# A change to a kernel

A Trainium2 kernel in raw Bass. Each change is traced through the code before it is run; then its result is given, and at the end why.

## The inputs

From the reference program:

~~~python
kernel_name = 'mk_audio_tower_d1_tok_audfeat1024_r4_b59509'
~~~

The reference program's inputs, by name, type and shape:

~~~text
x: float32 [64, 1, 750]
L0_tok_w1: float32 [32, 1, 15]
L0_tok_b1: float32 [32]
L0_tok_w2: float32 [64, 32, 7]
L0_tok_b2: float32 [64]
L0_tok_w3: float32 [256, 64, 9]
L0_tok_b3: float32 [256]
L0_tok_w4: float32 [256, 8, 3]
L0_tok_b4: float32 [256]
L0_tok_w5: float32 [256, 256, 1]
L0_tok_b5: float32 [256]
L0_tok_rope_freqs: float32 [8]
L0_tok_norm_w: float32 [256]
L0_attn_w_qkv: float32 [256, 3072]
L0_attn_w_out: float32 [1024, 256]
L0_attn_b_out: float32 [256]
L0_attn_ln_gamma: float32 [256]
L0_attn_ln_beta: float32 [256]
L0_ffn_Wg: float32 [256, 8]
L0_ffn_W1: float32 [8, 256, 512]
L0_ffn_W2: float32 [8, 512, 256]
~~~

## The kernel

This version passes the check below. Parts that the changes do not touch are left out, as marked.

~~~python
from contextlib import ExitStack
import concourse.bass as bass
from concourse import mybir
F32 = mybir.dt.float32
F32R = mybir.dt.float32r
BF16 = mybir.dt.bfloat16
ALU = mybir.AluOpType
ACT = mybir.ActivationFunctionType
AX = mybir.AxisListType
P = 128
CLIPS = 64
FRAMES = 5
DIM = 256
KC = DIM // P
HEADS, HEAD_DIM = 32, 32
INNER = HEADS * HEAD_DIM
HC = INNER // P
EXPERTS, HIDDEN = 8, 512
HK = HIDDEN // P
Q4 = 4
GROUP_CLIPS = 6
GT = GROUP_CLIPS * FRAMES
GROUPS = -(-CLIPS // GROUP_CLIPS)
STACKS = -(-GROUPS // Q4)
SLOTS = STACKS * P
TOK = GROUPS * GT
FULL_GROUPS = CLIPS // GROUP_CLIPS
REST_CLIPS = CLIPS - FULL_GROUPS * GROUP_CLIPS
C1, K1, S1, PAD1 = 32, 15, 8, 7
PER = 4
PAIR = 2
WINDOW = S1 * (PAIR - 1) + K1
L1 = 94
BLOCKS = 25
SETS = 4
SET = -(-BLOCKS // SETS)
# ... lines 37 to 39 left out
PAIRS = (K3 + 1) // 2
H2_COLS = (PAD3 + L2) // 2 + 1
PARITIES = 2
BANK = 512
C2_PAIRS = ((0, 3), (3, 6), (6, 10), (10, 12))
CONV2_BANK = (4, 5, 6, 0)
CONV5_BANK = (0, 1, 7)
PAIR_COUNT = HC // 2
UNITS = STACKS * PAIR_COUNT
DEPTH = 3
SCOLS = 2 * GT
PROJ_BANK = 4
PROJ_BANKS = 2
OUT_BANK = (6, 7, 5)
TURN_BANK = (4, 4, 5)
ORDER = ((0, 0), (0, 1), (0, 2), (1, 0), (1, 1), (1, 2), (2, 0), (2, 1), (3, 0), (3, 1), (2, 2), (3, 2))
UP_BANK = (1, 2, 3, 0)
ACC_BANK = (4, 5)
SHARE_BANK = (6, 7)
FINAL_BANK = (1, 2, 3)
REAL = CLIPS * FRAMES
TILE = GT * Q4
AHEAD = 2
WARM = (6, 1, 11, 3, 3, 5)
RAW_SLOTS, SPLIT_SLOTS = 4, 3
ECOLS = KC * HIDDEN + HK * DIM
PIECES = 4
PIECE = ECOLS // PIECES
SCALE = float(HEAD_DIM) ** -0.5
PI = 3.14159265358979
TWO_PI_HI, TWO_PI_MID, TWO_PI_LO = 6.28125, 1.9353071693331003e-03, 1.025271e-11
ROUNDER = 12582912.0
LN_EPS, RMS_EPS, ATT_EPS, TOP_EPS = 1e-5, 1e-8, 1e-6, 1e-8
COL_B1, COL_B2, COL_B3, COL_B4, COL_FRAME, COL_FREQ, COL_PHASE, COL_SIGN, SMALL = 0, 1, 2, 4, 6, 7, 39, 71, 103
ROW_NORM, ROW_BOUT, ROW_GAMMA, ROW_BETA, ROW_B5, ROWS = range(6)
def unit_of(u):
    p, s = ORDER[u]
    return s, p, min(Q4, GROUPS - Q4 * s)
def build(nc, xw, small, w2, w3, w45, rows, consts, w_qkv, w_out, W1, W2, out):
    with ExitStack() as ctx:
        def sb(name, shape, dt=F32, life=ctx):
            return life.enter_context(nc.sbuf_tensor(name, shape, dt))
        def sem(name):
            return ctx.enter_context(nc.semaphore(name))
# ... lines 84 to 133 left out
        ropa = sb("ropa", [P, STACKS, DIM])
# ... lines 135 to 141 left out
        stats = sb("stats", [P, STACKS, 6])
        mv = sb("mv", [P, 3, STACKS, 2])
# ... lines 144 to 165 left out
        out_s = x5
        acc_s = ropa[:].rearrange("p s d -> p (s d)")[:, 0:KC * REAL].rearrange("p (k t) -> p k t", k=KC)
        ps = ctx.enter_context(nc.psum_tensor("ps", [P, 8, BANK], F32))
# ... lines 169 to 186 left out
        root = [sem(f"root{i}") for i in range(4)]
        stat_ready = [None] + [sem(f"stat_ready{i}") for i in range(1, 4)]
        mv_ready = [None] + [sem(f"mv_ready{i}") for i in range(1, 4)]
        h_ready = sem("h_ready")
# ... lines 191 to 196 left out
        pv_mm, att_high, att_low, att_zero = sem("pv_mm"), sem("att_high"), sem("att_low"), sem("att_zero")
        out_mm, out_read, hb_ready = sem("out_mm"), sem("out_read"), sem("hb_ready")
        raw_high, raw_low = sem("raw_high"), sem("raw_low")
        gate_mm, g_step, g_exp, den_ready = sem("gate_mm"), sem("g_step"), sem("g_exp"), sem("den_ready")
        up_mm, relu_done, sq_done = sem("up_mm"), sem("relu_done"), sem("sq_done")
        hid_high, hid_low = sem("hid_high"), sem("hid_low")
        relu_out, down_mm = sem("relu_out"), sem("down_mm")
        sel_ready, root_ready, root_split = sem("sel_ready"), sem("root_ready"), sem("root_split")
        root_turned, spread_ready = sem("root_turned"), sem("spread_ready")
        spread_mm, share_out = sem("spread_mm"), sem("share_out")
        acc_out, final_mm, final_dve, final_act = sem("acc_out"), sem("final_mm"), sem("final_dve"), sem("final_act")
        stored, stored_act = sem("stored"), sem("stored_act")
        def v(s, *halves):
            return ("project", [("v", s, half) for half in halves])
        def qk(p, first=0, end=4):
            return ("project", [(kind, hc) for hc in (2 * p, 2 * p + 1) for kind in "qk"][first:end])
        before_units = [v(0, 0), ("turn 1", 1), v(0, 1), v(1, 0), ("turn 1", 2), v(1, 1), qk(0)]
        fill_a = {0: [v(2, 0)], 1: [qk(1, 0, 1)], 2: [qk(1, 2, 3)], 3: [qk(2, 1, 2)], 4: [qk(2, 3, 4)], 5: [qk(3, 1, 2)],
                  6: [qk(3, 3, 4), ("out", 0)], 7: [("out", 2), ("out", 3)], 8: [("out", 5)], 9: [("out", 7)],
                  10: [("out", 8)], 11: [("out", 9)]}
        fill_b = {0: [v(2, 1)], 1: [qk(1, 1, 2)], 2: [qk(1, 3, 4), qk(2, 0, 1)], 3: [qk(2, 2, 3)], 4: [qk(3, 0, 1)],
                  5: [qk(3, 2, 3)], 6: [("out", 1)], 7: [("out", 4)], 8: [("out", 6)], 9: [], 10: [], 11: [("out", 10)]}
        plan = before_units + [it for u in range(UNITS) for it in (*fill_a[u], *fill_b[u])]
        first_unit = [ORDER.index((0, s)) for s in range(STACKS)]
        last_unit = [ORDER.index((PAIR_COUNT - 1, s)) for s in range(STACKS)]
        items = [it for what, some in plan if what == "project" for it in some]
        item_at = {it: i for i, it in enumerate(items)}
        piece_order = [4, 5, 0, 2, 1, 3]
        def piece_of(it):
            if it[0] == "v":
                return 4 + it[2]
            return (0 if it[0] == "q" else 2) + it[1] // 4
        split_after = {0: [], 1: [(0, 0)], 2: [(0, 1)], 3: [(0, 2)], 4: [(0, 3)], 5: [], 6: [(1, 0), (1, 1), (2, 1)],
                       7: [(2, 0), (1, 3), (3, 1)], 8: [(1, 2), (3, 0)], 9: [], 10: [], 11: []}
        late_first = {2: (2, 2), 3: (2, 3), 5: (4, 0), 6: (4, 1)}
        late_after = {e: [] for e in range(EXPERTS)}
        late_after[0] = [(3, 2), (3, 3)]
        for e in range(1, EXPERTS - 1):
            if e + 1 >= SPLIT_SLOTS:
                late_after[e] += [(e + 2, 2), (e + 2, 3)]
            if e + 3 < EXPERTS:
                late_after[e] += [(e + 4, 0), (e + 4, 1)]
        def late_with(n):
            some, m = late_after[n // HK], n % HK + len(late_after[n // HK]) - HK
            return some[m:m + 1] if m >= 0 else []
        split_order = [it for some in (*split_after.values(), late_first.values(), *late_after.values()) for it in some]
        def for_pool(j, piece):
            return j > SPLIT_SLOTS or (j >= 1 and piece % 2 == 1) or (j >= 2 and piece >= PIECES // 2)
# ... lines 245 to 247 left out
        def down_done(e):
            return KC * (e + 1)
        def moving(x, kc, first=0, end=GROUPS):
            return x[:, kc, :].rearrange("p (g t) -> p g t", t=32)[:, first:end, 0:GT]
        def compact(x, s):
            groups = min(Q4, GROUPS - Q4 * s)
            return x[:, :, GT * Q4 * s:GT * (Q4 * s + groups)].rearrange("p k (g t) -> p k g t", t=GT)
        def turned_ps(n, s, bank):
            src = ps[:, bank, 0:KC * P].rearrange("p (k i) -> p k i", k=KC)
            if n == 0:
                return src
            return src.rearrange("p k (g t) -> p k g t", t=32)[:, :, 0:min(Q4, GROUPS - Q4 * s), 0:GT]
        def turned_to(x, n, s):
            return x[:, :, P * s:P * (s + 1)] if n == 0 else compact(x, s)
        def up_at(n):
            return ps[:, UP_BANK[n % HK], 0:REAL]
        def share_ps(e):
            return ps[:, SHARE_BANK[e % 2], 0:REAL]
        def square_at(n):
            return up_at(n) if n >= AHEAD * HK else relu[:, n, :]
        def parts_ready(pe, e, part):
            for piece in (2 * part, 2 * part + 1):
                pe.wait_ge(raw_high, high_at[e + 1, piece])
                pe.wait_ge(raw_low_pool if for_pool(e + 1, piece) else raw_low, low_at[e + 1, piece])
        def pads(x):
            g = x.rearrange("p n (g t) -> p n g t", t=32)
            return g[:, :, 0:GROUPS, GT:], g[:, :, GROUPS, :]
        def product(pe, dst, pairs, start=True, stop=True):
            for i, ((w_hi, w_lo), (x_hi, x_lo)) in enumerate(pairs):
                pe.matmul(dst, w_hi, x_hi, start=(start and i == 0), stop=False)
                pe.matmul(dst, w_hi, x_lo, start=False, stop=False)
                last = pe.matmul(dst, w_lo, x_hi, start=False, stop=(stop and i == len(pairs) - 1))
            return last
        def att_copy(dst, u):
            s, p, quads = unit_of(u)
            d = dst[:, 2 * p:2 * p + 2, P * s:P * (s + 1)].rearrange("p c (q i) -> p q c i", q=Q4)
            a = ps[:, 0:Q4, 0:SCOLS].rearrange("p q (c t) -> p q c t", t=GT)
            return d[:, 0:quads, :, 0:GT], a[:, 0:quads]
# ... lines 286 to 288 left out
        def _(sp):
# ... lines 290 to 296 left out
            def load_qkv(some):
                for i in some:
                    a = slice(BANK * i, BANK * (i + 1))
                    sp.dma_start(qkv_raw[:, :, a], qkv_v[:, :, a]).then_inc(ld_qkv[i], 16)
# ... lines 301 to 325 left out
            for i in (0, 2):
                sp.wait_ge(final_dve, i // 2 + 1)
                n = min(P, REAL - P * i)
                sp.dma_start(out_rows[P * i:P * i + n, :], out_s[0:n, i, :]).then_inc(stored, 16)
            sp.wait_ge(stored, 32)
            sp.wait_ge(stored_act, 16)
        @block.tensor
        def _(pe):
            def keep_warm(n, bank, columns=BANK):
                for _ in range(n):
                    pe.matmul(ps[:, bank, 0:columns], zeros[:, 0:P], zeros[:, 0:columns], start=True, stop=True)
# ... lines 337 to 348 left out
            def bias(s):
                pe.matmul(ps[:, CONV5_BANK[s], 0:DIM], ones_s[:], b5_s[:], start=True, stop=False)
# ... lines 351 to 390 left out
            for s in range(STACKS):
# ... lines 392 to 394 left out
                mm.then_inc(conv5_mm, 1)
            def turn(n, s, bank):
                pe.wait_ge(xn_ready, STACKS * n + s + 1)
                for k in range(KC):
                    mm = pe.transpose(ps[:, bank, P * k:P * (k + 1)], xn[:, s, P * k:P * (k + 1)], ident_s)
                mm.then_inc(xT_mm, 1)
            def split_ready(n):
                pe.wait_ge(xT_high, n)
                pe.wait_ge(xT_low, n)
# ... lines 404 to 448 left out
            def pv(u):
                s, p, quads = unit_of(u)
                pe.wait_ge(s_turn, u + 1)
                if p == 0:
                    pe.wait_ge(proj_out, item_at[("v", s, 1)] + 1)
                pe.wait_ge(s_shift, min(u + 2, UNITS))
                if u == UNITS - 1:
                    pe.wait_ge(att_high, u)
                    pe.wait_ge(att_low, u)
                for hcl in range(2):
                    for b in range(Q4):
                        head = 4 * (2 * p + hcl) + b
                        for q in range(quads):
                            mm = pe.matmul(ps[32 * b:32 * b + 32, q, GT * hcl:GT * (hcl + 1)],
                                           v_s[32 * q:32 * q + GT, s, 32 * head:32 * head + 32],
                                           probT[32 * q:32 * q + GT, u % DEPTH, 2 * b + hcl, 0:GT],
                                           start=True, stop=True)
                mm.then_inc(pv_mm, 1)
            def out_project(u):
                s, p, quads = unit_of(u)
                dst = ps[:, OUT_BANK[s], 0:DIM]
                if u == first_unit[s]:
                    if s == 0:
                        pe.wait_ge(raw_high, PIECES)
                        pe.wait_ge(raw_low, PIECES)
                        pe.wait_ge(ld_rows, 16)
                    elif s == STACKS - 1:
                        pe.wait_ge(proj_out, len(items))
                    pe.matmul(dst, ones_s[:], rows_s[0:1, ROW_BOUT, :], start=True, stop=False)
                pe.wait_ge(att_high, u + 1)
                pe.wait_ge(att_low, u + 1)
                a = slice(P * s, P * (s + 1))
                mm = product(pe, dst, [((att_hi[:, hc, a], att_lo[:, hc, a]), (wout_hi[:, hc, :], wout_lo[:, hc, :]))
                                       for hc in (2 * p, 2 * p + 1)], start=False, stop=(u == last_unit[s]))
                if u == last_unit[s]:
                    mm.then_inc(out_mm, 1)
            pe.wait_ge(ld_consts, 16)
            keep_warm(WARM[2], 6)
            turn(0, 0, 0)
            keep_warm(WARM[3], 6)
            split_ready(1)
            def fill(steps):
                for what, arg in steps:
                    if what == "turn 1":
                        turn(0, arg, arg)
                    elif what == "out":
                        out_project(arg)
                    else:
                        if arg[0][0] == "v":
                            split_ready(arg[0][1] + 1)
                        else:
                            split_ready(STACKS)
                        project(arg)
            fill(before_units)
            for u in range(UNITS):
                scores(u)
                fill(fill_a[u])
                if u >= 1:
                    pv(u - 1)
                fill(fill_b[u])
            pv(UNITS - 1)
            out_project(UNITS - 1)
            turn(1, 0, TURN_BANK[0])
            keep_warm(WARM[4], 0)
            split_ready(STACKS + 1)
            turn(1, 1, TURN_BANK[1])
            def up(e, some=range(HK), first=0, end=REAL):
                parts_ready(pe, e, 0)
                slot = e % SPLIT_SLOTS
                for m in some:
                    n = HK * e + m
                    if HK <= n <= AHEAD * HK + HK - 1:
                        pe.wait_ge(relu_out, n - HK + 1)
                    elif n >= HK:
                        pe.wait_ge(hid_low, n - HK + 1)
                    pairs = []
                    for k in range(KC):
                        at = k * HIDDEN + P * m
                        pairs.append(((exp_hi[:, slot, at:at + P], exp_lo[:, slot, at:at + P]),
                                      (xT_hi[:, k, first:end], xT_lo[:, k, first:end])))
                    mm = product(pe, ps[:, UP_BANK[m], first:end], pairs)
                    if end == REAL:
                        mm.then_inc(up_mm, 1)
            def gate(s):
                a = slice(TILE * s, TILE * (s + 1))
                product(pe, ps[0:TILE, SHARE_BANK[0], EXPERTS * s:EXPERTS * (s + 1)],
                        [((xT_hi[:, k, a], xT_lo[:, k, a]), (gate_hi[:, k, :], gate_lo[:, k, :]))
                         for k in range(KC)]).then_inc(gate_mm, 1)
            def turn_roots():
                pe.wait_ge(root_split, 2)
                for s in range(STACKS):
                    mm = pe.transpose(ps[0:2 * EXPERTS, SHARE_BANK[1], TILE * s:TILE * (s + 1)],
                                      croot_rl[0:TILE, s, :].bitcast(F32), ident_s[0:TILE, 0:TILE])
                mm.then_inc(root_turned, 1)
            def spread(e):
                pe.wait_ge(spread_ready, 1)
                if e == 0:
                    pe.wait_ge(sel_ready, 1)
                if 2 <= e < 2 + AHEAD:
                    pe.wait_ge(relu_done, HK * (e - 1))
                elif e >= 2:
                    pe.wait_ge(share_out, e - 2 - AHEAD + 1)
                pe.matmul(share_ps(e), sel_s[:, e, :], spread_in[:, 0:REAL], start=True, stop=True).then_inc(spread_mm, 1)
            def down(e, m, some=range(HK)):
                if m == 0:
                    parts_ready(pe, e, 1)
                slot = e % SPLIT_SLOTS
                for k in some:
# ... lines 557 to 560 left out
                    w_hi, w_lo = exp_hi[:, slot, at:at + P], exp_lo[:, slot, at:at + P]
                    x_hi, x_lo = hid_hi[:, n % (2 * HK), 0:REAL], hid_lo[:, n % (2 * HK), 0:REAL]
                    dst = ps[:, ACC_BANK[m], 0:REAL]
                    pe.matmul(dst, w_hi, x_hi, start=False, stop=False)
                    pe.matmul(dst, w_hi, x_lo, start=False, stop=False)
# ... lines 566 to 569 left out
            def add_residual():
                pe.wait_ge(h_ready, 2 * STACKS)
                for m in range(KC):
                    pe.matmul(ps[:, ACC_BANK[m], 0:REAL], zeros[:, 0:P], zeros[:, 0:REAL], start=True, stop=False)
                    for s in range(STACKS):
                        real = min(GT * Q4, REAL - GT * Q4 * s)
                        whole = real // GT
                        at = GT * Q4 * s
                        pe.matmul(ps[:, ACC_BANK[m], at:at + GT * whole], h[:, s, P * m:P * (m + 1)],
                                  ident_s.rearrange("p (g t) -> p g t", t=32)[:, 0:whole, 0:GT],
                                  start=False, stop=False, skip_group_check=True)
                        if real % GT:
                            pe.matmul(ps[:, ACC_BANK[m], at + GT * whole:at + real], h[:, s, P * m:P * (m + 1)],
                                      ident_s[:, 32 * whole:32 * whole + real % GT], start=False, stop=False,
                                      skip_group_check=True)
            def turn_out(m):
                pe.wait_ge(acc_out, m + 1)
                for i in range(STACKS):
                    n = min(P, REAL - P * i)
                    mm = pe.transpose(ps[0:n, FINAL_BANK[i], P * m:P * (m + 1)], acc_s[:, m, P * i:P * i + n], ident_s)
                    if m == KC - 1:
                        mm.then_inc(final_mm, 1)
            keep_warm(WARM[5], 0)
            pe.wait_ge(gate_split, 2)
            gate(0)
            split_ready(STACKS + 2)
            gate(1)
            pe.wait_ge(out_read, STACKS)
            turn(1, 2, TURN_BANK[2])
            up(0, range(0, 2), 0, 2 * TILE)
            split_ready(STACKS + 3)
            gate(2)
            up(0, range(0, 2), 2 * TILE, REAL)
            up(0, range(2, HK))
            up(1, range(0, 2))
            turn_roots()
            up(1, range(2, HK))
            add_residual()
            spread(0)
            spread(1)
            up(2)
            down(0, 0)
            down(0, 1)
            spread(2)
            for e in range(1, EXPERTS - 1):
                down(e, 0)
                down(e, 1)
                if e + 2 < EXPERTS:
                    spread(e + 2)
                    up(e + 2)
            down(EXPERTS - 1, 0)
            down(EXPERTS - 1, 1, range(0, 2))
# ... lines 622 to 625 left out
        def _(act):
# ... lines 627 to 632 left out
            for r in range(SETS):
# ... lines 634 to 636 left out
                if r == 0:
                    lo, edge = CLIPS, (slice(96, P), 0)
                elif r == SETS - 1:
                    hi, edge = n - CLIPS, (slice(0, 32), n - CLIPS)
                if edge:
# ... lines 642 to 673 left out
            def scaled(s):
                act.wait_ge(root[0], s + 1)
                act.wait_ge(rope_y, s + 1)
                act.activation(h[:, s, :], ropa[:, s, :], ACT.Copy, scale=rstd[:, 0, s:s + 1]).then_inc(h_ready, 1)
            def turned(n, s, bank):
                act.wait_ge(xT_mm, STACKS * n + s + 1)
                act.activation(turned_to(xT_hi, n, s), turned_ps(n, s, bank), ACT.Copy).then_inc(xT_high, 1)
            def copy_out(some):
                for it in some:
                    i = item_at[it]
                    act.wait_ge(proj_mm, i + 1)
                    bank = PROJ_BANK + i % PROJ_BANKS
                    if it[0] == "v":
                        dst, src = v_s[:, it[1], BANK * it[2]:BANK * (it[2] + 1)], ps[:, bank, :]
                    else:
                        dst, src = (qT if it[0] == "q" else kT)[:, it[1], :], ps[:, bank, 0:TOK]
                    act.activation(dst, src, ACT.Copy).then_inc(proj_out, 1)
            def exponentials(u):
                act.wait_ge(s_shift, u + 1)
                e = prob[:, u % DEPTH, :, 0:GT]
                act.activation(e, e, ACT.Exp, scale=SCALE).then_inc(s_exp, 1)
            def attended(u):
                act.wait_ge(pv_mm, u + 1)
                if u == 0:
                    act.wait_ge(att_zero, 1)
                dst, src = att_copy(att_hi, u)
                act.activation(dst, src, ACT.Copy).then_inc(att_high, 1)
            def split(j, piece):
                act.wait_ge(ld_raw[j % RAW_SLOTS], 32 * (j // RAW_SLOTS + 1))
                if j >= 1:
                    if j <= SPLIT_SLOTS:
                        act.wait_ge(proj_mm, len(items))
                    elif piece < PIECES // 2:
                        act.wait_ge(up_mm, HK * (j - SPLIT_SLOTS))
                    else:
                        act.wait_ge(down_mm, down_done(j - SPLIT_SLOTS - 1))
                a = slice(PIECE * piece, PIECE * (piece + 1))
                dst = wout_hi[:].rearrange("p k d -> p (k d)") if j == 0 else exp_hi[:, (j - 1) % SPLIT_SLOTS, :]
                act.activation(dst[:, a], raw[:, j % RAW_SLOTS, a], ACT.Copy).then_inc(raw_high, 1)
            def follow(steps):
                for what, arg in steps:
                    if what == "project":
                        copy_out(arg)
                    elif what == "turn 1":
                        turned(0, arg, arg)
# ... lines 719 to 751 left out
            for m in range(KC):
                act.wait_ge(down_mm, down_done(EXPERTS - 1) - KC + m + 1)
                act.activation(acc_s[:, m, :], ps[:, ACC_BANK[m], 0:REAL], ACT.Copy).then_inc(acc_out, 1)
            act.wait_ge(final_mm, 2)
            act.activation(out_s[:, 1, :], ps[:, FINAL_BANK[1], 0:DIM], ACT.Copy).then_inc(final_act, 1)
            act.wait_ge(final_act, 1)
            act.dma_start(out_rows[P:2 * P, :], out_s[:, 1, :]).then_inc(stored_act, 16)
        @block.gpsimd
        def _(pool):
# ... lines 761 to 770 left out
            def inverse_root(kind, s, src, scale, eps):
                pool.tensor_scalar(var[:, kind, s:s + 1], src, scale, eps, ALU.mult, ALU.add).then_inc(rstd_var, 1)
                n_root[0] += 1
                pool.wait_ge(rstd_var, n_root[0])
                pool.tensor_tensor(rstd[:, kind, s:s + 1], var[:, kind, s:s + 1], power[:, 0:1], ALU.pow)\
                    .then_inc(root[kind], 1)
            def rms_root(s):
                inverse_root(0, s, ssq[:, s:s + 1], 1.0 / DIM, RMS_EPS)
            def joint_root(s):
                pool.wait_ge(squares, s + 1)
                pool.tensor_scalar(ssq[:, STACKS + s:STACKS + s + 1], ssq[:, s:s + 1], LN_EPS / DIM, LN_EPS * RMS_EPS,
                                   ALU.mult, ALU.add).then_inc(eps_ready, 1)
                pool.wait_ge(mv_ready[1], s + 1)
                pool.wait_ge(eps_ready, s + 1)
                pool.tensor_tensor(var[:, 1, s:s + 1], mv[:, 0, s, 1:2], ssq[:, STACKS + s:STACKS + s + 1], ALU.add)\
                    .then_inc(rstd_var, 1)
                n_root[0] += 1
                pool.wait_ge(rstd_var, n_root[0])
                pool.tensor_tensor(rstd[:, 1, s:s + 1], var[:, 1, s:s + 1], power[:, 0:1], ALU.pow).then_inc(root[1], 1)
            def ln_root(kind, s):
                pool.wait_ge(mv_ready[kind], s + 1)
                inverse_root(kind, s, mv[:, kind - 1, s, 1:2], 1.0, ATT_EPS if kind == 2 else LN_EPS)
            for s in range(STACKS):
                joint_root(s)
# ... lines 795 to 811 left out
            def normed(u):
                pool.wait_ge(s_inv, u + 1)
                e = prob[:, u % DEPTH, :, 0:GT]
                pool.tensor_tensor(e, e, ssum[:, u % DEPTH, :, None].broadcast_to([P, Q4 * 2, GT]), ALU.mult)\
                    .then_inc(s_norm, 1)
            def split(j, piece):
                a = slice(PIECE * piece, PIECE * (piece + 1))
                slot = (j - 1) % SPLIT_SLOTS
                pool.wait_ge(raw_high, high_at[j, piece])
                pool.tensor_tensor(exp_lo[:, slot, a], raw[:, j % RAW_SLOTS, a], exp_hi[:, slot, a].bitcast(F32),
                                   ALU.subtract).then_inc(raw_low_pool, 1)
            for u in range(UNITS):
                normed(u)
                if u >= 1:
                    for j, piece in split_after[u - 1]:
                        if for_pool(j, piece):
                            split(j, piece)
                if u == last_unit[0] + 2:
                    ln_root(2, 0)
            ln_root(3, 0)
            ln_root(2, 1)
            ln_root(2, 2)
            ln_root(3, 1)
            ln_root(3, 2)
            pool.wait_ge(den_ready, 1)
            pool.tensor_tensor(gden[0:TILE, 1, :], gden[0:TILE, 0, :], power[0:TILE, 0:1].broadcast_to([TILE, STACKS]), ALU.pow)\
                .then_inc(root_ready, 1)
            for j, piece in late_first.values():
                split(j, piece)
            for e in range(EXPERTS):
                for j, piece in late_after[e]:
                    split(j, piece)
        @block.vector
        def _(dve):
            dve.memset(zeros[:], 0.0).then_inc(zeros_ready, 1)
# ... lines 847 to 854 left out
            def angle_step(ins):
                n_angle[0] += 1
                ins.then_inc(angle, 1)
                dve.wait_ge(angle, n_angle[0])
# ... lines 859 to 869 left out
            def round_qkv(n):
                a = slice(BANK * piece_order[n], BANK * (piece_order[n] + 1))
                dve.wait_ge(ld_qkv[piece_order[n]], 16)
                dve.tensor_copy(qkv_hi[:, :, a], qkv_raw[:, :, a]).then_inc(qkv_high, 1)
            def rest_qkv(n):
                a = slice(BANK * piece_order[n], BANK * (piece_order[n] + 1))
                dve.wait_ge(qkv_high, n + 1)
                dve.tensor_tensor(qkv_lo[:, :, a], qkv_raw[:, :, a], qkv_hi[:, :, a].bitcast(F32), ALU.subtract)\
                   .then_inc(qkv_low, 1)
# ... lines 879 to 893 left out
            def rope_products(s):
                dve.wait_ge(conv5_act, s + 1)
                if s == 0:
                    dve.wait_ge(table_n, 2)
                dve.tensor_tensor(ropa[:, s, :], x5[:, s, :], cos_n, ALU.mult).then_inc(rope_part, 1)
                x, b, sn = (v[:].rearrange("p (h d) -> p h d", d=16) for v in (x5[:, s, :], ropb[:, s, :], sin_n))
                for i in range(2):
                    dve.tensor_tensor(b[:, :, i::2], x[:, :, 1 - i::2], sn[:, :, i::2], ALU.mult).then_inc(rope_part, 1)
            def rope_sum(s):
                dve.wait_ge(rope_part, 3 * (s + 1))
                dve.tensor_tensor(ropa[:, s, :], ropa[:, s, :], ropb[:, s, :], ALU.add).then_inc(rope_y, 1)
            def moments(kind, s, src, ready, count):
                dve.wait_ge(ready, count)
                dve.bn_stats(stats[:, s, :], src[:, s, :]).then_inc(stat_ready[kind], 1)
                dve.wait_ge(stat_ready[kind], s + 1)
                dve.bn_aggr(mv[:, kind - 1, s, :], stats[:, s, :]).then_inc(mv_ready[kind], 1)
            def normalize(kind, s):
                src = ropa if kind == 1 else h
                dve.wait_ge(root[kind], s + 1)
                dve.wait_ge(mv_ready[kind], s + 1)
                dve.tensor_scalar(xn[:, s, :], src[:, s, :], mv[:, kind - 1, s, 0:1], rstd[:, kind, s:s + 1],
                                  ALU.subtract, ALU.mult).then_inc(xn_ready, 1)
            def turned(n, s, bank):
                dve.wait_ge(xT_high, STACKS * n + s + 1)
                dve.tensor_tensor(turned_to(xT_lo, n, s), turned_ps(n, s, bank), turned_to(xT_hi, n, s).bitcast(F32),
                                  ALU.subtract).then_inc(xT_low, 1)
# ... lines 920 to 939 left out
            def top(u):
                dve.wait_ge(score_mm, u + 1)
                src = ps[:, 0:Q4, 0:SCOLS].rearrange("p b (c t) -> p b c t", t=GT)
                dve.tensor_reduce(smax[:, u % DEPTH].rearrange("p (b c) -> p b c", b=Q4), src, AX.X, ALU.max).then_inc(s_max, 1)
            def shift(u):
                dve.wait_ge(s_max, u + 1)
                if u == 0:
                    dve.wait_ge(prob_zero, 1)
                if u >= DEPTH:
                    dve.wait_ge(s_turn, u - DEPTH + 1)
                src = ps[:, 0:Q4, 0:SCOLS].rearrange("p b (c t) -> p b c t", t=GT)
                m = smax[:, u % DEPTH].rearrange("p (b c) -> p b c", b=Q4)
                dst = prob[:, u % DEPTH].rearrange("p (b c) t -> p b c t", b=Q4)[:, :, :, 0:GT]
                dve.tensor_tensor(dst, src, m[:, :, :, None].broadcast_to([P, Q4, 2, GT]), ALU.subtract).then_inc(s_shift, 1)
            def sums(u):
                dve.wait_ge(s_exp, u + 1)
                dve.tensor_reduce(ssum[:, u % DEPTH], prob[:, u % DEPTH, :, 0:GT], AX.X, ALU.add).then_inc(s_sum, 1)
            def inverse(u):
                dve.wait_ge(s_sum, u + 1)
                dve.reciprocal(ssum[:, u % DEPTH], ssum[:, u % DEPTH]).then_inc(s_inv, 1)
            def turn_probs(u):
                dve.wait_ge(s_norm, u + 1)
                if u >= DEPTH:
                    dve.wait_ge(pv_mm, u - DEPTH + 1)
                dve.transpose(probT[:, u % DEPTH].rearrange("p c t -> p (c t)"),
                              prob[:, u % DEPTH].rearrange("p c t -> p (c t)")).then_inc(s_turn, 1)
            def attended(u):
                dve.wait_ge(att_high, u + 1)
                (dst, src), (hi, _) = att_copy(att_lo, u), att_copy(att_hi, u)
                dve.tensor_tensor(dst, src, hi.bitcast(F32), ALU.subtract).then_inc(att_low, 1)
            def split(j, piece):
                dve.wait_ge(raw_high, high_at[j, piece])
                a = slice(PIECE * piece, PIECE * (piece + 1))
                if j == 0:
                    dst, hi = wout_lo[:].rearrange("p k d -> p (k d)"), wout_hi[:].rearrange("p k d -> p (k d)")
                else:
                    dst, hi = exp_lo[:, (j - 1) % SPLIT_SLOTS, :], exp_hi[:, (j - 1) % SPLIT_SLOTS, :]
                dve.tensor_tensor(dst[:, a], raw[:, j % RAW_SLOTS, a], hi[:, a].bitcast(F32), ALU.subtract)\
                   .then_inc(raw_low, 1)
            def centred(s):
                if s == 0:
                    dve.wait_ge(ld_rows, 16)
                out_s = ps[:, OUT_BANK[s], 0:DIM]
                dve.wait_ge(out_mm, s + 1)
                dve.bn_stats(stats[:, s, :], out_s).then_inc(stat_ready[2], 1)
                dve.wait_ge(stat_ready[2], s + 1)
                dve.bn_aggr(mv[:, 1, s, :], stats[:, s, :]).then_inc(mv_ready[2], 1)
                dve.wait_ge(mv_ready[2], s + 1)
                dve.scalar_tensor_tensor(out=ropa[:, s, :], in0=out_s, scalar=mv[:, 1, s, 0:1],
                                         in1=rows_s[:, ROW_GAMMA, :], op0=ALU.subtract, op1=ALU.mult).then_inc(out_read, 1)
            def residual(s):
                dve.wait_ge(out_read, s + 1)
                dve.wait_ge(root[2], s + 1)
                dve.wait_ge(hb_ready, s + 1)
                dve.scalar_tensor_tensor(out=h[:, s, :], in0=ropa[:, s, :], scalar=rstd[:, 2, s:s + 1],
                                         in1=hb[:, s, :], op0=ALU.mult, op1=ALU.add).then_inc(h_ready, 1)
                moments(3, s, h, h_ready, STACKS + s + 1)
            for u in range(UNITS):
                top(u)
                shift(u)
                if u >= 1:
                    for j, piece in split_after[u - 1]:
                        if not for_pool(j, piece):
                            split(j, piece)
                sums(u)
                inverse(u)
                if u >= 1:
                    attended(u - 1)
                if u == UNITS - 2:
                    centred(0)
                elif u == UNITS - 1:
                    residual(0)
                turn_probs(u)
            centred(1)
            attended(UNITS - 1)
            normalize(3, 0)
            centred(2)
            residual(1)
            turned(1, 0, TURN_BANK[0])
            residual(2)
            normalize(3, 1)
            normalize(3, 2)
            turned(1, 1, TURN_BANK[1])
            turned(1, 2, TURN_BANK[2])
            def gate():
                n_gate = [0]
                def step(ins):
                    n_gate[0] += 1
                    ins.then_inc(g_step, 1)
                    dve.wait_ge(g_step, n_gate[0])
                def wide(x):
                    return x[0:TILE, :, None].broadcast_to([TILE, STACKS, EXPERTS])
                logits = ps[0:TILE, SHARE_BANK[0], 0:STACKS * EXPERTS].rearrange("p (s e) -> p s e", s=STACKS)
                exps = gprob[0:TILE, :, 0:EXPERTS]
                dve.wait_ge(gate_mm, STACKS)
                step(dve.tensor_reduce(gmax[0:TILE], logits, AX.X, ALU.max))
                step(dve.tensor_tensor(logit[0:TILE], logits, wide(gmax), ALU.subtract))
                dve.wait_ge(g_exp, 1)
                for s in range(STACKS):
                    dve.max(gtop[0:TILE, s, :], gprob[0:TILE, s, 0:EXPERTS])
                step(dve.tensor_reduce(gsum[0:TILE], exps, AX.X, ALU.add))
                step(dve.scalar_tensor_tensor(out=gden[0:TILE, 1, :], in0=gsum[0:TILE], scalar=TOP_EPS,
                                              in1=gtop[0:TILE, :, 0], op0=ALU.mult, op1=ALU.add))
                dve.tensor_tensor(gden[0:TILE, 0, :], gden[0:TILE, 1, :], gtop[0:TILE, :, 1], ALU.add).then_inc(den_ready, 1)
                step(dve.tensor_copy(gfind[0:TILE, :, 0:2], gtop[0:TILE, :, 0:2]))
                for s in range(STACKS - 1):
                    dve.match_replace(gleft[0:TILE, s, :], gfind[0:TILE, s, :], gprob[0:TILE, s, :], -2.0)
                step(dve.match_replace(gleft[0:TILE, STACKS - 1, :], gfind[0:TILE, STACKS - 1, :],
                                       gprob[0:TILE, STACKS - 1, :], -2.0))
                dve.wait_ge(g_exp, 2)
                step(dve.scalar_tensor_tensor(out=ghalf[0:TILE], in0=gleft[0:TILE, :, 0:EXPERTS], scalar=-1.5,
                                              in1=ghalf[0:TILE], op0=ALU.is_lt, op1=ALU.mult))
                dve.wait_ge(root_ready, 1)
                step(dve.tensor_tensor(croot[0:TILE], ghalf[0:TILE],
                                       gden[0:TILE, 1, :, None].broadcast_to([TILE, STACKS, EXPERTS]), ALU.mult))
# ... lines 1055 to 1071 left out
            def low_part(n):
                dve.wait_ge(sq_done, n + 1)
                dve.wait_ge(hid_high, n + 1)
                if n >= 2 * HK:
                    dve.wait_ge(down_mm, down_done(n // HK - 2))
                dve.tensor_tensor(hid_lo[:, n % (2 * HK), :], square_at(n), hid_hi[:, n % (2 * HK), :].bitcast(F32),
                                  ALU.subtract).then_inc(hid_low, 1)
            gate()
            dve.tensor_copy(croot_rl[0:TILE, :, 0:EXPERTS], croot[0:TILE]).then_inc(root_split, 1)
            dve.wait_ge(root_split, 1)
            dve.tensor_tensor(croot_rl[0:TILE, :, EXPERTS:], croot[0:TILE],
                              croot_rl[0:TILE, :, 0:EXPERTS].bitcast(F32), ALU.subtract).then_inc(root_split, 1)
            dve.wait_ge(root_turned, 1)
            dve.tensor_copy(spread_in[0:2 * EXPERTS, 0:REAL], ps[0:2 * EXPERTS, SHARE_BANK[1], 0:REAL]).then_inc(spread_ready, 1)
            for n in range(0, HK * EXPERTS, HK):
                rise(n)
                rise(n + 1)
                low_part(n)
                rise(n + 2)
                low_part(n + 1)
                rise(n + 3)
                low_part(n + 2)
                low_part(n + 3)
            for i in (0, 2):
                n = min(P, REAL - P * i)
                dve.wait_ge(final_mm, i + 1)
                dve.tensor_copy(out_s[0:n, i, :], ps[0:n, FINAL_BANK[i], 0:DIM]).then_inc(final_dve, 1)
_OUT = ((CLIPS, FRAMES, DIM), "float32")
def kernel(**inputs):
# ... lines 1101 to 1108 left out
    before = S1 * (PER - 1) + PAD1
# ... lines 1110 to 1122 left out
    small[:, COL_SIGN:COL_SIGN + 32] = np.concatenate([np.ones(16, f), np.tile(np.array([-1.0, 1.0], f), 8)])
# ... lines 1124 to 1128 left out
    small[:, COL_B1] = np.tile(a["L0_tok_b1"], PER)
    small[:, COL_B2] = np.tile(a["L0_tok_b2"], 2)
    small[:, COL_B3:COL_B3 + 2] = a["L0_tok_b3"].reshape(KC, P).T
    small[:, COL_B4:COL_B4 + 2] = a["L0_tok_b4"].reshape(KC, P).T
    small[:, COL_FREQ:COL_FREQ + 32] = np.tile(np.repeat(a["L0_tok_rope_freqs"], 2), 2)
# ... lines 1134 to 1152 left out
    pick[:2 * EXPERTS] = np.tile(np.eye(EXPERTS, dtype=f), (2, 1))
# ... lines 1154 to 1160 left out
    for name, value in arrays.items():
        sent[f"in_{name}"] = np.ascontiguousarray(value)
        args.append(nc.dram_tensor(f"in_{name}", value.shape, mybir.dt.from_np(value.dtype), kind="ExternalInput").ap())
    out = nc.dram_tensor("out_tokens", _OUT[0], mybir.dt.from_np(np.dtype(_OUT[1])), kind="ExternalOutput").ap()
# ... lines 1165 to 1167 left out
~~~

## The check

Each version is built for the chip and then run in the instruction-level simulator with its race detector on. The run must end, and the outputs must be finite and agree with the reference within bounds. A version can fail by a data race, a semaphore race, a deadlock, NaN or inf, wrong values, a read of memory that it has not written, or a refusal by the build. The simulator fills memory that was never written with NaN and refuses most reads of bytes that still belong to an earlier tile. The race detector takes semaphore waits and drains, with what follows from them, as order. Queue order serves between TensorE's matmuls and transposes, except in the row-tile case below; on another engine it does not order a compute instruction's write after an earlier compute instruction's read, whatever the distance. It also counts as data races, when nothing orders them, two engines on one PSUM bank and 32-partition quadrant, reads included; two matmuls from different row tiles of one tiling mode into one bank and quadrant; and two Pool instructions in which different Q7 cores both read or both write the same 16 partitions, the cores being counted from each operand's start partition. A wait on an engine's compute instruction covers its earlier compute instructions. Most reads of SBUF or PSUM bytes last written under another tensor's name are refused, padding included.

## Change 1, to the kernel above

~~~diff
--- before.py
+++ after.py
@@ -52,7 +52,7 @@
 PROJ_BANKS = 2
 OUT_BANK = (6, 7, 5)
 TURN_BANK = (4, 4, 5)
-ORDER = ((0, 0), (0, 1), (0, 2), (1, 0), (1, 1), (1, 2), (2, 0), (2, 1), (3, 0), (3, 1), (2, 2), (3, 2))
+ORDER = ((0, 0), (0, 1), (0, 2), (1, 0), (1, 1), (2, 0), (2, 1), (3, 0), (3, 1), (1, 2), (2, 2), (3, 2))
 UP_BANK = (1, 2, 3, 0)
 ACC_BANK = (4, 5)
 SHARE_BANK = (6, 7)
@@ -60,7 +60,9 @@
 REAL = CLIPS * FRAMES
 TILE = GT * Q4
 AHEAD = 2
-WARM = (6, 1, 11, 3, 3, 5)
+WARM = (6, 1, 11, 3)
+STAY_WARM = {9: 2, 10: 3, 11: 3}
+TAIL_WARM = (3, 3)
 RAW_SLOTS, SPLIT_SLOTS = 4, 3
 ECOLS = KC * HIDDEN + HK * DIM
 PIECES = 4
@@ -211,11 +213,12 @@
         def qk(p, first=0, end=4):
             return ("project", [(kind, hc) for hc in (2 * p, 2 * p + 1) for kind in "qk"][first:end])
         before_units = [v(0, 0), ("turn 1", 1), v(0, 1), v(1, 0), ("turn 1", 2), v(1, 1), qk(0)]
-        fill_a = {0: [v(2, 0)], 1: [qk(1, 0, 1)], 2: [qk(1, 2, 3)], 3: [qk(2, 1, 2)], 4: [qk(2, 3, 4)], 5: [qk(3, 1, 2)],
-                  6: [qk(3, 3, 4), ("out", 0)], 7: [("out", 2), ("out", 3)], 8: [("out", 5)], 9: [("out", 7)],
-                  10: [("out", 8)], 11: [("out", 9)]}
-        fill_b = {0: [v(2, 1)], 1: [qk(1, 1, 2)], 2: [qk(1, 3, 4), qk(2, 0, 1)], 3: [qk(2, 2, 3)], 4: [qk(3, 0, 1)],
-                  5: [qk(3, 2, 3)], 6: [("out", 1)], 7: [("out", 4)], 8: [("out", 6)], 9: [], 10: [], 11: [("out", 10)]}
+        fill_a = {0: [v(2, 0)], 1: [qk(1, 1, 2)], 2: [qk(1, 3, 4)], 3: [qk(2, 1, 2)], 4: [qk(2, 3, 4)], 5: [qk(3, 1, 2)],
+                  6: [qk(3, 3, 4)], 7: [("out", 1), ("out", 3)], 8: [("out", 5)], 9: [("out", 7)], 10: [("out", 8)],
+                  11: [("out", 9)]}
+        fill_b = {0: [qk(1, 0, 1)], 1: [qk(1, 2, 3)], 2: [v(2, 1), qk(2, 0, 1)], 3: [qk(2, 2, 3)], 4: [qk(3, 0, 1)],
+                  5: [qk(3, 2, 3)], 6: [("out", 0)], 7: [("out", 2), ("out", 4)], 8: [("out", 6)], 9: [], 10: [],
+                  11: [("out", 10)]}
         plan = before_units + [it for u in range(UNITS) for it in (*fill_a[u], *fill_b[u])]
         first_unit = [ORDER.index((0, s)) for s in range(STACKS)]
         last_unit = [ORDER.index((PAIR_COUNT - 1, s)) for s in range(STACKS)]
@@ -226,8 +229,8 @@
             if it[0] == "v":
                 return 4 + it[2]
             return (0 if it[0] == "q" else 2) + it[1] // 4
-        split_after = {0: [], 1: [(0, 0)], 2: [(0, 1)], 3: [(0, 2)], 4: [(0, 3)], 5: [], 6: [(1, 0), (1, 1), (2, 1)],
-                       7: [(2, 0), (1, 3), (3, 1)], 8: [(1, 2), (3, 0)], 9: [], 10: [], 11: []}
+        split_after = {0: [], 1: [(0, 0)], 2: [(0, 1)], 3: [(0, 2)], 4: [(0, 3)], 5: [], 6: [(1, 0), (1, 1)],
+                       7: [(2, 0), (2, 1)], 8: [(1, 3)], 9: [(3, 1)], 10: [(1, 2)], 11: [(3, 0)]}
         late_first = {2: (2, 2), 3: (2, 3), 5: (4, 0), 6: (4, 1)}
         late_after = {e: [] for e in range(EXPERTS)}
         late_after[0] = [(3, 2), (3, 3)]
@@ -506,12 +509,16 @@
                 if u >= 1:
                     pv(u - 1)
                 fill(fill_b[u])
+                if u in STAY_WARM:
+                    keep_warm(STAY_WARM[u], PROJ_BANK)
             pv(UNITS - 1)
+            turn(1, 0, TURN_BANK[0])
+            pe.wait_ge(out_read, 1)
+            keep_warm(TAIL_WARM[0], OUT_BANK[0])
             out_project(UNITS - 1)
-            turn(1, 0, TURN_BANK[0])
-            keep_warm(WARM[4], 0)
             split_ready(STACKS + 1)
             turn(1, 1, TURN_BANK[1])
+            keep_warm(TAIL_WARM[1], OUT_BANK[0])
             def up(e, some=range(HK), first=0, end=REAL):
                 parts_ready(pe, e, 0)
                 slot = e % SPLIT_SLOTS
@@ -589,18 +596,17 @@
                     mm = pe.transpose(ps[0:n, FINAL_BANK[i], P * m:P * (m + 1)], acc_s[:, m, P * i:P * i + n], ident_s)
                     if m == KC - 1:
                         mm.then_inc(final_mm, 1)
-            keep_warm(WARM[5], 0)
             pe.wait_ge(gate_split, 2)
             gate(0)
             split_ready(STACKS + 2)
             gate(1)
+            up(0, range(0, 3), 0, 2 * TILE)
             pe.wait_ge(out_read, STACKS)
             turn(1, 2, TURN_BANK[2])
-            up(0, range(0, 2), 0, 2 * TILE)
+            up(0, range(3, HK), 0, 2 * TILE)
             split_ready(STACKS + 3)
             gate(2)
-            up(0, range(0, 2), 2 * TILE, REAL)
-            up(0, range(2, HK))
+            up(0, range(HK), 2 * TILE, REAL)
             up(1, range(0, 2))
             turn_roots()
             up(1, range(2, HK))
@@ -821,15 +827,17 @@
                 pool.tensor_tensor(exp_lo[:, slot, a], raw[:, j % RAW_SLOTS, a], exp_hi[:, slot, a].bitcast(F32),
                                    ALU.subtract).then_inc(raw_low_pool, 1)
             for u in range(UNITS):
+                if u == UNITS - 1:
+                    ln_root(2, 1)
                 normed(u)
-                if u >= 1:
+                if u == UNITS - 3:
+                    ln_root(2, 0)
+                elif u == UNITS - 2:
+                    ln_root(3, 0)
+                if 1 <= u < UNITS - 1:
                     for j, piece in split_after[u - 1]:
                         if for_pool(j, piece):
                             split(j, piece)
-                if u == last_unit[0] + 2:
-                    ln_root(2, 0)
-            ln_root(3, 0)
-            ln_root(2, 1)
             ln_root(2, 2)
             ln_root(3, 1)
             ln_root(3, 2)
@@ -976,16 +984,17 @@
                     dst, hi = exp_lo[:, (j - 1) % SPLIT_SLOTS, :], exp_hi[:, (j - 1) % SPLIT_SLOTS, :]
                 dve.tensor_tensor(dst[:, a], raw[:, j % RAW_SLOTS, a], hi[:, a].bitcast(F32), ALU.subtract)\
                    .then_inc(raw_low, 1)
-            def centred(s):
+            def out_stats(s):
                 if s == 0:
                     dve.wait_ge(ld_rows, 16)
-                out_s = ps[:, OUT_BANK[s], 0:DIM]
                 dve.wait_ge(out_mm, s + 1)
-                dve.bn_stats(stats[:, s, :], out_s).then_inc(stat_ready[2], 1)
+                dve.bn_stats(stats[:, s, :], ps[:, OUT_BANK[s], 0:DIM]).then_inc(stat_ready[2], 1)
+            def out_mean(s):
                 dve.wait_ge(stat_ready[2], s + 1)
                 dve.bn_aggr(mv[:, 1, s, :], stats[:, s, :]).then_inc(mv_ready[2], 1)
+            def centred(s):
                 dve.wait_ge(mv_ready[2], s + 1)
-                dve.scalar_tensor_tensor(out=ropa[:, s, :], in0=out_s, scalar=mv[:, 1, s, 0:1],
+                dve.scalar_tensor_tensor(out=ropa[:, s, :], in0=ps[:, OUT_BANK[s], 0:DIM], scalar=mv[:, 1, s, 0:1],
                                          in1=rows_s[:, ROW_GAMMA, :], op0=ALU.subtract, op1=ALU.mult).then_inc(out_read, 1)
             def residual(s):
                 dve.wait_ge(out_read, s + 1)
@@ -993,33 +1002,49 @@
                 dve.wait_ge(hb_ready, s + 1)
                 dve.scalar_tensor_tensor(out=h[:, s, :], in0=ropa[:, s, :], scalar=rstd[:, 2, s:s + 1],
                                          in1=hb[:, s, :], op0=ALU.mult, op1=ALU.add).then_inc(h_ready, 1)
+            def residual_moments(s):
                 moments(3, s, h, h_ready, STACKS + s + 1)
             for u in range(UNITS):
                 top(u)
                 shift(u)
-                if u >= 1:
+                if 1 <= u < UNITS - 1:
                     for j, piece in split_after[u - 1]:
                         if not for_pool(j, piece):
                             split(j, piece)
+                if u == UNITS - 3:
+                    out_stats(0)
+                elif u == UNITS - 2:
+                    residual(0)
+                elif u == UNITS - 1:
+                    out_mean(1)
+                    centred(1)
                 sums(u)
                 inverse(u)
                 if u >= 1:
                     attended(u - 1)
-                if u == UNITS - 2:
+                if u == UNITS - 3:
+                    out_mean(0)
+                elif u == UNITS - 2:
+                    residual_moments(0)
+                elif u == UNITS - 1:
+                    normalize(3, 0)
+                turn_probs(u)
+                if u == UNITS - 3:
                     centred(0)
-                elif u == UNITS - 1:
-                    residual(0)
-                turn_probs(u)
-            centred(1)
+                elif u == UNITS - 2:
+                    out_stats(1)
+            residual(1)
+            residual_moments(1)
             attended(UNITS - 1)
-            normalize(3, 0)
+            turned(1, 0, TURN_BANK[0])
+            normalize(3, 1)
+            out_stats(2)
+            out_mean(2)
             centred(2)
-            residual(1)
-            turned(1, 0, TURN_BANK[0])
+            turned(1, 1, TURN_BANK[1])
             residual(2)
-            normalize(3, 1)
+            residual_moments(2)
             normalize(3, 2)
-            turned(1, 1, TURN_BANK[1])
             turned(1, 2, TURN_BANK[2])
             def gate():
                 n_gate = [0]
@@ -1081,6 +1106,9 @@
             dve.wait_ge(root_split, 1)
             dve.tensor_tensor(croot_rl[0:TILE, :, EXPERTS:], croot[0:TILE],
                               croot_rl[0:TILE, :, 0:EXPERTS].bitcast(F32), ALU.subtract).then_inc(root_split, 1)
+            for u in (UNITS - 2, UNITS - 1):
+                for j, piece in split_after[u]:
+                    split(j, piece)
             dve.wait_ge(root_turned, 1)
             dve.tensor_copy(spread_in[0:2 * EXPERTS, 0:REAL], ps[0:2 * EXPERTS, SHARE_BANK[1], 0:REAL]).then_inc(spread_ready, 1)
             for n in range(0, HK * EXPERTS, HK):
~~~

### Trace

1. The hunks in order.
 - `ORDER`: unit (1,2) moves from index 5 to index 9.
 - `WARM` drops to four entries; `STAY_WARM` and `TAIL_WARM` are new.
 - `fill_a`/`fill_b`: q/k, v and "out" steps are rearranged.
 - `split_after`: pieces of slots 1 to 3 are spread over units 6 to 11.
 - PE unit loop and tail: warm matmuls go into bank `PROJ_BANK`=4 and `OUT_BANK[0]`=6; `turn(1, 0, ...)` moves before `out_project(11)`.
 - PE gate section: `up(0, ...)` is cut differently and the warm-up on bank 0 goes.
 - Pool: `ln_root` calls move into the loop.
 - DVE: `centred` becomes `out_stats`, `out_mean`, `centred`; `residual` and its moments part; the tail is reordered; splits of units 10 and 11 move behind the gate.

2. Unit order. The list is u0 (0,0), u1 (0,1), u2 (0,2), u3 (1,0), u4 (1,1), u5 (2,0), u6 (2,1), u7 (3,0), u8 (3,1), u9 (1,2), u10 (2,2), u11 (3,2). So `first_unit`=[0,1,2] and `last_unit`=[7,8,11]. `ORDER` is (p, s).

3. Are q/k projected before their scores? p=1 is needed at `scores(3)`. Its items are fill_b0 index 0, fill_a1 index 1, fill_b1 index 2, fill_a2 index 3: all before u3. p=2 is needed at u5: items come in fill_b2, fill_a3, fill_b3, fill_a4. p=3 is needed at u7: fill_b4, fill_a5, fill_b5, fill_a6. Each is issued in time. The waits in `scores` are left out; they presumably use `item_at`, which follows the plan.

4. Values: `pv(u)` with p == 0 waits `proj_out >= item_at[("v", s, 1)] + 1`. For u2 (s=2), v(2,1) is in fill_b2, and `pv(2)` runs in iteration 3 after fill_a3, so v(2,1) is already issued. v(2,0) is in fill_a0. The PE does not wait on its own later work. The follow order of ACT is partly left out; for v(2,1), ACT's copy belongs to fill_b2 and must precede ACT work waiting on pv(2). `follow` walks the same plan. For pv(0) at iteration 1, v(0,1) lies in `before_units`. pv(1) needs v(1,1), also there.

5. Out projections. `out_project(u)` waits `att_high >= u+1`, and pv(u) must be issued earlier. fill_b6 holds out 0; fill_a7 out 1 and 3; fill_b7 out 2 and 4; fill_a8 out 5; fill_b8 out 6; fill_a9 out 7; fill_a10 out 8; fill_a11 out 9; fill_b11 out 10. In iteration 11 pv(10) precedes fill_b11, good. For fill_a9, pv(7) was issued in iteration 8. DVE `attended(7)` runs in iteration 8, after `sums(8)`. No cycle.

6. Groups and banks. Stack 0 uses bank 6 from out 0, and ends with u7. Stack 1 uses bank 7 from out 1, which starts at fill_a7, and ends at u8. Stack 2 uses `OUT_BANK[2]`=5 from out 2 in fill_b7. Bank 5 is also a projection bank: `elif s == STACKS - 1: pe.wait_ge(proj_out, len(items))` covers its last read. The last project item is qk(3,3,4) in fill_a6, already issued. Stack 2 then stays open in bank 5 through u11: outs 2, 9, 10, 11. Does a warm matmul clear it? `STAY_WARM` writes bank 4, `TAIL_WARM` bank 6, both with `start=True` in their own bank. Bank 5 is safe.

7. Wait for `raw_high >= PIECES` and `raw_low >= PIECES` at out 0, now in fill_b6: splits of j=0 come in split_after 1 to 4, done by DVE in iterations 2 to 5. Good.

8. Bank 4 warm matmuls at u9, 10, 11: last bank-4 readers are the `proj_out` copies on ACT, ordered by out 2's `proj_out` wait in iteration 7. The next bank-4 writer is `turn(1, 0, 4)`, PE on PE. Full rows and a 128x128 shape give one row tile. Its reads are ACT `turned(1,0,4)` after `xT_mm`, and the STAY_WARM matmuls precede that. Afterwards bank 4 is an ACC_BANK, with add_residual waiting `h_ready >= 6`; is the bank-4 read by DVE `turned(1,0)` covered? `split_ready(STACKS+1)` covers both reads on the PE.

9. Bank 6 warm: after `pe.wait_ge(out_read, 1)`, which follows `centred(0)` reading bank 6; bn_stats earlier on DVE is covered by it. The second keep_warm comes after `turn(1, 1)`. Then `gate(0)` writes bank 6 on the same queue; its first reader waits `gate_mm`. Columns above 24 hold zeros. A later `spread(0)` writes bank 6 after gate reading: `spread_ready` comes after DVE gate reads. Closed.

10. `turn(1, 1, 4)` comes after `split_ready(STACKS+1)`=4, so bank 4 was read by ACT and DVE for stack 0. `turn(1, 2, 5)` waits `out_read >= 3`, so centred(2) has left bank 5. Does `turn(1,1)` deadlock? It waits `xn_ready >= 5`, from `normalize(3,1)`.

11. DVE tail as a dependency walk. `turn(1,0)` needs `normalize(3,0)` at u=11, before `out_project(11)` on PE. `normalize(3,0)` waits root[3]>=1 and mv_ready[3]>=1 from `residual_moments(0)` at u10. Root[3] is Pool `ln_root(3,0)` at u=10, after `normed(10)`, which needs `s_inv >= 11`, given by `inverse(10)` before the moments. Pool waits moments(0), which DVE issues before `turn_probs(10)`. Fine.

12. Pool u=9: after normed(9), `ln_root(2,0)` waits `mv_ready[2]>=1`, from `out_mean(0)` at DVE u9, after `out_stats(0)` which waits `out_mm>=1`. That comes from out 7 in fill_a9, after scores(9), before pv(8). Out 7 needs att_low(8 units), from `attended(7)` in DVE iteration 8. `out_stats(0)` sits before `sums(9)`; PE needs nothing from it. Does scores(9) wait for anything DVE still owes? `shift(9)` follows scores(9). OK. `residual(0)` at u10 waits root[2]>=1 from Pool u9 after normed(9). Good.

13. u10 end: `out_stats(1)` waits `out_mm>=2`, from out 8 in fill_a10, needing `attended(8)` in iteration 9. Good. u11: `out_mean(1)`, `centred(1)`, before sums(11). Pool at u=11: `ln_root(2,1)` before `normed(11)` waits `mv_ready[2]>=2`, from out_mean(1), before inverse(11). No cycle. `normalize(3,0)` sits before turn_probs(11); root[3] came at Pool u10.

14. `residual(1)`, `residual_moments(1)`: root[2]>=2 comes at Pool u11. `moments` waits `h_ready >= STACKS + 2`=5 and writes `stats[:,1]`; out_mean(1)'s read of it is covered by `mv_ready[2]>=2` in `centred(1)`. For s=0, `centred(0)` waited mv_ready[2]>=1; s=2 likewise. `mv[:, 1, s]` and `mv[:, 2, s]` are distinct slots.

15. `normalize(3,1)` precedes `out_stats(2)` and needs root[3]>=2. Pool order after the loop: `ln_root(2, 2)`, then `ln_root(3, 1)`. `ln_root(2,2)` waits `mv_ready[2] >= 3`, whose only source is `out_mean(2)` on DVE, printed after `normalize(3, 1)`:
`normalize(3, 1)` / `out_stats(2)` / `out_mean(2)`.
DVE waits for root[3]>=2, which Pool gives only after mv_ready[2]>=3, which DVE gives only later. Is there another source? Are root increments elsewhere? root[3] is incremented only in `inverse_root(kind, ...)` for kind 3: the diff leaves Pool calls `ln_root(2, 2)`, `ln_root(3, 1)`, `ln_root(3, 2)` after the loop, and `ln_root(3, 0)` inside it. Pool lines 795 to 811 are left out, but precede the loop; a kind-3 root there would have to wait `mv_ready[3]`, which needs the attention, so none fits.

16. Check of the order against the diff: the context lines `ln_root(2, 2)`, `ln_root(3, 1)`, `ln_root(3, 2)` are unchanged, and the deleted ones are `ln_root(3, 0)` and `ln_root(2, 1)`. On DVE the added sequence reads `turned(1, 0, ...)`, `normalize(3, 1)`, `out_stats(2)`, `out_mean(2)`. Waits execute in order on each queue, so the cycle stands: DVE sits at `dve.wait_ge(root[kind], s + 1)` with root[3]=1, Pool at `pool.wait_ge(mv_ready[kind], s + 1)` with mv_ready[2]=2. In the passing code `centred(2)` stood before `normalize(3, 1)`, which fed Pool first.

17. Remaining places, briefly. The later DVE splits (1,2) are piece 2 of j=1, and (3,0) is j=3 piece 0: `for_pool` gives False for both, so DVE owns them. `parts_ready(e=0, 1)` is only asked by `down(0)`, after gate work. `up(0, range(3, HK), 0, 2*TILE)` writes bank 0, whose s-readers finished with attention.

18. Weighing: no printed order before this point shows a race, and the cycle of step 15 is met on every schedule, at the start of the stack-1 normalization. The forecast is a hang with DVE and Pool waiting on each other.

Verdict before the run: it deadlocks (chance of passing: 3 in 100).

### Result

The version deadlocked.

~~~text
DeadlockException: Deadlock detected!
simulate(): machine quiescent with 46 timeline(s) still parked — deadlock:
  core 0 I-1416: parked on SemWait { wait: SyncWait { sync_type: semaphore, id: 157, ant_name: Some("xn_ready"), wait_mode: sem_ge_imm, wait_value: Some(5), wait_reg: None }, receive_overhead_ns: 29 }
  core 0 I-2329: parked on SemWait { wait: SyncWait { sync_type: semaphore, id: 158, ant_name: Some("xT_mm"), wait_mode: sem_ge_imm, wait_value: Some(5), wait_reg: None }, receive_overhead_ns: 8 }
[cut]
~~~

## Trying a fix

Step 15 found it. `xn_ready` 5 is the wait of `turn(1, 1, ...)` for `normalize(3, 1)`; `xT_mm` 5 is the wait for that turn. The rest is cut. Pool must supply root[3]=2 before waiting for mv_ready[2]=3; swapping its two calls keeps the new DVE order.

~~~diff
--- before.py
+++ after.py
@@ -839,6 +839,6 @@
                         if for_pool(j, piece):
                             split(j, piece)
+            ln_root(3, 1)
             ln_root(2, 2)
-            ln_root(3, 1)
             ln_root(3, 2)
             pool.wait_ge(den_ready, 1)
~~~

`ln_root(3, 1)` needs only `residual_moments(1)`, which DVE issues before `normalize(3, 1)`. Then `out_mean(2)` feeds `ln_root(2, 2)`, which feeds `residual(2)`, and `ln_root(3, 2)` follows its moments. The `rstd_var` counts follow call order and the slots are distinct. The remaining risk is a hidden ACT order or a race that the early stop concealed, chiefly around the delayed splits and bank 6; the printed waits appear to cover both. Chance of passing: 85 in 100.

The patched version passed the check.

The run confirms that the swap clears the stop and that the new Vector order then ends with right values; the patched version was not run on a chip. The patch cures the fault: two Pool calls trade places, no wait is added and the change stays whole. The later `ln_root(2, 2)` gives up only its place before `ln_root(3, 1)`. No run tested the delayed splits or the warm matmuls alone, so the pass speaks for those hunks only together with the rest of the change.

## Why change 1 failed

The deciding rule is from the code: each engine meets its waits in program order, so two engines whose next waits each need an increment that stands later in the other's program never go on. Before the change `centred(2)`, which then held the `bn_aggr` that feeds `ln_root(2, 2)`, stood ahead of `normalize(3, 1)`. A chip would hang as well (not run): the Trainium skill's page on debugging hangs lists unsatisfiable semaphore waits as a usual cause.

The trace in hindsight. The forecast was right, by the right cause. Step 15 decided it and holds; the values that step 16 gives at the stop follow from the code, while the printed part of the message does not show the Vector and Pool waits themselves. Step 16's list of deleted Pool calls leaves out `ln_root(2, 0)`, which moves within the loop, and nothing rests on it. Step 15's claim that the left-out Pool lines hold no kind-3 root was an inference, and the deadlock bears it out. Step 3's remark on the waits in `scores` and step 4's on the walk of `follow` rested on left-out lines; the pass of the patched version shows that no fault lies there in the simulator, not how those lines are written. For the bank 4 and bank 6 warm matmuls of steps 8 and 9, it shows that they stand with the rest of the change, though no run took them alone. No second fault was named, and the runs showed none.

To carry over. When the steps of one engine's tail are reordered, list for each moved wait and each moved increment the engines at the other end, and check that no feeding engine first waits, directly or through another engine, for something now placed behind the wait that it feeds. Here the Pool root calls were made to follow the new Vector order; placing `out_stats(2)` and `out_mean(2)` ahead of `normalize(3, 1)` would also break this cycle (not run).
